# A change to a kernel

A Trainium2 kernel in raw Bass. Each change is traced through the code before it is run; then its result is given, and at the end why.

## The inputs

From the reference program:

~~~python
kernel_name = 'mk_lm_tower_d1_tok_ids1024_r4_835627'
~~~

The reference program's inputs, by name, type and shape:

~~~text
x: int32 [4, 512]
L0_tok_weight: float32 [256, 50257]
L0_tok_bias: float32 [256]
L0_attn_Wq: float32 [256, 128]
L0_attn_Wk: float32 [256, 128]
L0_attn_Wv: float32 [256, 256]
L0_attn_Wgk1: float32 [256, 16]
L0_attn_Wgk2: float32 [16, 128]
L0_attn_bgk2: float32 [128]
L0_attn_Wg: float32 [256, 256]
L0_attn_gnw: float32 [16]
L0_attn_Wo: float32 [256, 256]
L0_ffn_wq: float32 [256, 256]
L0_ffn_wk: float32 [256, 256]
L0_ffn_wv: float32 [256, 256]
L0_ffn_wo: float32 [256, 256]
L0_ffn_w_router: float32 [256, 8]
L0_ffn_wg: float32 [8, 256, 704]
L0_ffn_wu: float32 [8, 256, 704]
L0_ffn_wd: float32 [8, 704, 256]
L0_ffn_g1: float32 [256]
L0_ffn_g2: float32 [256]
~~~

## The kernel

This version passes the check below. Parts that the changes do not touch are left out, as marked.

~~~python
from contextlib import ExitStack
import numpy as np
import concourse.bass as bass
from concourse import mybir
ALU = mybir.AluOpType
ACT = mybir.ActivationFunctionType
AX = mybir.AxisListType
F32 = mybir.dt.float32
F16 = mybir.dt.float16
I32 = mybir.dt.int32
P = 128
B, T, D = 4, 512, 256
KC = D // P
TT = T // P
NT = B * TT
H = 16
DK, DV = 8, 16
# ... lines 18 to 21 left out
UH, U = 8, B * H // 8
VW = UH * (HD + 1) + 32 - (HD + 1)
ST = 64
X, HID, TOP = 8, 704, 2
HC = [(c * P, min(P, HID - c * P)) for c in range(-(-HID // P))]
XT = (NT * P * TOP + X * (P - 1)) // P
ROWS = XT * P
# ... lines 29 to 32 left out
def shape_constants():
    i = np.arange(P)
    inv = 1.0 / 10000.0 ** (np.arange(0, HD, 2, dtype=np.float32) / HD)
    ang = np.einsum("i,j->ij", np.arange(T, dtype=np.float32), inv)
    cos = np.cos(np.concatenate([ang, ang], -1)).astype(np.float32)
    sin = np.sin(np.concatenate([ang, ang], -1)).astype(np.float32)
    sin[:, :HD // 2] *= -1
    tile = lambda a: np.ascontiguousarray(a.reshape(TT, P, HD).transpose(1, 0, 2).reshape(P, -1))
    gate = np.ones(T, np.float32)
    gate[::SUB] = 0
    rows = H * DK
    e_reset = np.ones((X, NT), np.float32)
    e_reset[:, 0] = 0
    f = lambda a: np.ascontiguousarray(a, np.float32)
    parts = [
        ("ident", f(np.eye(P))),
        ("upto", f(i[:, None] <= i[None, :])),
        ("before", f(i[:, None] < i[None, :])),
        ("ones", f(np.ones((P, P)))),
        ("cos", tile(cos)), ("sin", tile(sin)),
        ("powers", f(np.broadcast_to(np.float32(-0.5), (P, TT * H)))),
        ("rank8", f(np.broadcast_to(X - np.arange(X), (P, X)))),
        ("ereset", f(np.broadcast_to(e_reset.reshape(-1), (P, X * NT)))),
# ... lines 56 to 62 stand in the diff
        ("subreset", f(np.broadcast_to(gate, (P, T)))),
        ("headblock", f(np.arange(rows)[:, None] // DK == np.arange(H * DV)[None, :] // DV)),
        ("headmean", f((heads[:, None] == heads[None, :]) / DV)),
        ("headmask", f((np.arange(rows)[:, None] // DK) % HPG == np.arange(HPG)[None, :])),
    ]
    half = [
        ("ident16", np.eye(P)),
        ("future_k", np.where(i[None, :] > i[:, None], NEVER, 0)),
        ("future_q", np.where(i[:, None] > i[None, :], NEVER, 0)),
    ]
    return packed(parts), packed(first), packed([(n, a.astype(np.float16)) for n, a in half])
def packed(parts):
    at, where = 0, {}
    for name, a in parts:
        where[name] = (at, a.shape[1])
        at += a.shape[1]
    return np.ascontiguousarray(np.concatenate([a for _, a in parts], 1)), where
UNROLL = True
CONST, CONST_FIRST, CONST_HALF = shape_constants()
class Arena:
    def __init__(self, tensor, words):
        self.tensor, self.words, self.at = tensor, words, 0
    def take(self, *shape, dtype=F32):
        n = int(np.prod(shape))
        words = n if dtype != F16 else n // 2
        assert self.at + words <= self.words, (self.at, words, self.words)
        ap = self.tensor[:, self.at:self.at + words]
        self.at += words
        if dtype != F32:
            ap = ap.bitcast(dtype)
        if len(shape) > 1:
            names = "abcd"[:len(shape)]
            ap = ap.rearrange(f"p ({' '.join(names)}) -> p {' '.join(names)}",
                              **{k: v for k, v in zip(names, shape)})
        return ap
def spread(ap, axis, n):
    ap = ap.unsqueeze(axis)
    shape = list(ap.shape)
    shape[axis] = n
    return ap.broadcast_to(shape)
def nds(t):
    return bass.ds(t, 1)
# ... lines 105 to 112 left out
    def __init__(self, eng, sem, base=0):
        self.eng, self.sem, self.base, self.n = eng, sem, base, 0
    def after(self, ins):
        self.n += 1
        ins.then_inc(self.sem, 1)
        self.eng.wait_ge(self.sem, self.base + self.n)
def linear_attention(nc, ctx, s):
    ar = Arena(s.scratch, s.scratch_words)
# ... lines 121 to 147 left out
    ps, c = s.psum, s.const
    oT = lambda k: ps[:, 4 + k, :]
    v_of = lambda t: vz[:, t, :, 0:4:3, :]
    names = ["h", "mv", "rstd", "xn", "xTp", "xT", "z1p", "z1", "gkp", "qp", "kp", "vp", "v", "gp", "th", "sg", "zb",
             "lsig", "ls", "dout", "exps", "kst", "qx", "ksTp", "ksT", "ap", "att", "used", "sp", "sadd", "oT", "sq",
             "msp", "ln", "rinv", "og", "yp", "dve", "act", "pool"]
    sem = {n: ctx.enter_context(nc.semaphore("gla_" + n)) for n in names}
    block = ctx.enter_context(nc.Block())
    @block.gpsimd
    def _(eng):
        eng.wait_ge(s.const_in, 32)
        o = Order(eng, sem["pool"])
        for b in range(B):
            eng.wait_ge(sem["mv"], b + 1)
            if b:
                eng.wait_ge(sem["xn"], b * TT)
            o.after(eng.tensor_scalar(rstd, mv[:, :, 1], 1e-5, None, ALU.add))
            eng.tensor_tensor(rstd, rstd, c("powers")[:, 0:TT], ALU.pow).then_inc(sem["rstd"], 1)
            if b == 0:
                s.gather_tokens(eng, range(TT, NT))
    @block.sync
    def _(eng):
        s.load_attention_weights(eng)
    @block.scalar
    def _(eng):
        eng.wait_ge(s.const_in, 32)
        o = Order(eng, sem["act"])
        def x_and_low_rank(b):
            for k in range(KC):
                eng.wait_ge(sem["xTp"], b * KC + k + 1)
# ... lines 178 to 211 left out
        for b in range(B):
# ... lines 213 to 218 left out
            if b + 1 < B:
                x_and_low_rank(b + 1)
            one_over_rms(b)
    @block.tensor
    def _(eng):
        eng.wait_ge(s.const_in, 32)
        def transposes(b):
            for k in range(KC):
# ... lines 227 to 230 left out
                m.then_inc(sem["xTp"], 1)
# ... lines 232 to 255 left out
        def chunks(b):
# ... lines 257 to 277 left out
            for t in range(TT):
# ... lines 279 to 284 left out
                for g in range(G):
                    eng.wait_ge(sem["att"], b * TT * G + t * G + g + 1)
                    for j in (0, 2, 1, 3):
                        pair = (g * HPG + j) // 2
                        rows = slice(32 * (pair % 4), 32 * (pair % 4) + 32)
                        m = eng.matmul(ps[rows, 4 + pair // 4, cols],
# ... lines 291 to 315 left out
        for b in range(B):
            chunks(b)
            eng.wait_ge(sem["att"], (b + 1) * TT * G)
            if b + 1 < B:
                transposes(b + 1)
            mean_squares(b)
            if b + 1 < B:
# ... lines 323 to 325 left out
    @block.vector
    def _(eng):
# ... lines 328 to 332 left out
        def moments(b):
            hb = s.h[:, b * TT:(b + 1) * TT, :]
            eng.wait_ge(s.rows_in[b], 16 * TT)
            o.after(eng.tensor_tensor(hb, hb, spread(s.tok_bias, 1, TT), ALU.add))
# ... lines 337 to 347 left out
        def layernorm(b):
            eng.wait_ge(sem["mv"], b + 1)
            eng.wait_ge(sem["rstd"], b + 1)
            if b:
                eng.wait_ge(sem["xTp"], b * KC)
# ... lines 353 to 355 left out
        def gate_bias(b):
            eng.wait_ge(sem["gkp"], b + 1)
            eng.tensor_scalar(zb, ps[:, 7, :], s.bgk2, None, ALU.add).then_inc(sem["zb"], 1)
        def queries_and_keys(b):
# ... lines 360 to 362 left out
            eng.tensor_tensor_scan(ls, c("subreset"), zb, 0.0, ALU.mult, ALU.add).then_inc(sem["ls"], 1)
# ... lines 364 to 393 left out
        def gate(b):
            for k in range(KC):
                eng.wait_ge(sem["th"], b * KC + k + 1)
                eng.scalar_tensor_tensor(sg[:, k, :], th, 1.0, ps[:, 6 + k, :], ALU.add, ALU.mult)\
                   .then_inc(sem["sg"], 1)
                eng.wait_ge(sem["sg"], b * KC + k + 1)
        def chunks(b):
            for t in range(TT):
                for g in range(G):
# ... lines 403 to 406 left out
                    eng.tensor_tensor(att[:, g, :, :], ps[:, g, :].rearrange("p (j n) -> p j n", j=HPG),
                                      spread(c("upto"), 1, HPG), ALU.mult).then_inc(sem["att"], 1)
                    if g == 1 and t < TT - 1:
# ... lines 410 to 412 left out
                        if t:
                            o.after(m)
                            m = eng.scalar_tensor_tensor(state[:, (t + 1) % 2, :], state[:, t % 2, :],
                                                         dec[:, t:t + 1], dstate, ALU.mult, ALU.add)
                        m.then_inc(sem["sadd"], 1)
                        eng.wait_ge(sem["sadd"], b * (TT - 1) + t + 1)
                if b + 1 < B and t == 1:
                    moments(b + 1)
                if b + 1 < B and t == 2:
# ... lines 422 to 427 left out
        def add_outputs(b):
            for i in range(2):
                eng.wait_ge(sem["yp"], b * 2 + i + 1)
                hh = s.h[:, b * TT + 2 * i:b * TT + 2 * i + 2, :]
                eng.tensor_tensor(hh, hh, ps[:, 4 + i, :].rearrange("p (t d) -> p t d", t=2),
                                  ALU.add).then_inc(sem["h"], 1)
# ... lines 434 to 436 left out
        for b in range(B):
# ... lines 438 to 442 left out
            if b + 1 < B:
                gate_bias(b + 1)
            normalise(b)
        add_outputs(B - 1)
def softmax_attention(nc, ctx, s):
    ar = Arena(s.scratch, s.scratch_words)
# ... lines 449 to 465 left out
    stats, mv, rn = ar.take(TT, 6), ar.take(B, TT, 2), ar.take(B, 2, TT)
# ... lines 467 to 469 left out
    ps, c = s.psum, s.const
    OUT, TAIL, MAXB, STK = 3, 4, 5, 7
    at = {0: 0, 1: 4, 3: 7, 2: 8}
# ... lines 473 to 475 left out
    sem = {n: ctx.enter_context(nc.semaphore("att_" + n)) for n in names}
    block = ctx.enter_context(nc.Block())
    has_next = lambda u: u + 1 < U
    new_sequence = lambda u: u >= 0 and u % 2 == 0 and u // 2 + 1 < B
    closing = lambda u: u >= 2 and u % 2 == 0
    routing_turn = lambda u: u >= 3 and u % 2
    @block.gpsimd
    def _(eng):
        o = Order(eng, sem["pool"])
        def split(n):
            eng.wait_ge(sem[f"w{n % 2}"], 16 * (n // 2 + 1))
            w, w16 = stage[:, n % 2, :], (s.wg, s.wu)[n % 2]
            o.after(eng.tensor_scalar(w, w, W_SCALE, None, ALU.mult))
            o.after(eng.tensor_copy(w16[:, n // 2, 0, :], w))
            eng.tensor_tensor(w16[:, n // 2, 1, :], w, w16[:, n // 2, 0, :], ALU.subtract).then_inc(sem["split"], 1)
        def norm_factors(b):
            eng.wait_ge(sem["mv"], b + 1)
            eng.tensor_scalar(rn[:, b, 0, :], mv[:, b, :, 1], 1e-5, None, ALU.add).then_inc(sem["pool"], 1)
            eng.tensor_scalar(rn[:, b, 1, :], mv[:, b, :, 1], 1.0 + 1e-6, 1e-11, ALU.mult, ALU.add)\
               .then_inc(sem["pool"], 1)
            o.n += 2
            eng.wait_ge(sem["pool"], o.n)
            r = rn[:, b].rearrange("p a t -> p (a t)")
            eng.tensor_tensor(r, r, c("powers")[:, 0:2 * TT], ALU.pow).then_inc(sem["rn"], 1)
        def rms_factors(b):
            eng.wait_ge(sem["ssq"], (b + 1) * TT)
            o.after(eng.tensor_scalar(r2, ssq, 1.0 / D, 1e-6, ALU.mult, ALU.add))
            eng.tensor_tensor(r2, r2, c("powers")[:, 0:TT], ALU.pow).then_inc(sem["r2"], 1)
        chunks = iter(range(2 * X * KC))
        def splits(n):
            for _ in range(n):
                split(next(chunks))
        norm_factors(0)
        for u in range(-1, U):
            splits(1 if u in (-1, U - 1) else 2)
            if new_sequence(u):
                norm_factors(u // 2 + 1)
            splits(1 if u in (-1, U - 1) else 2)
            if closing(u):
                rms_factors(u // 2 - 1)
        rms_factors(B - 1)
    @block.sync
    def _(eng):
        def store_tokens(b):
            eng.wait_ge(sem["n2"], (b + 1) * TT)
            eng.dma_start(s.tokens[b * TT * P:(b + 1) * TT * P, :].rearrange("(t p) d -> p t d", p=P),
                          s.n2[:, b * TT:(b + 1) * TT, :]).then_inc(s.tokens_out, 16)
        for n in range(2 * X * KC):
            if n >= 2:
                eng.wait_ge(sem["split"], n - 1)
            eng.dma_start(stage[:, n % 2, :], s.wgu_dram[n % 2][n // 2]).then_inc(sem[f"w{n % 2}"], 16)
            if n in (18, 26):
                store_tokens((n - 18) // 8)
        store_tokens(2)
        for b in range(3):
            eng.wait_ge(s.tokens_out, 16 * (b + 1))
            eng.wait_ge(sem["nTp"], (b + 1) * KC)
            for n in (2 * b, 2 * b + 1):
                s.load_down(eng, n)
        store_tokens(3)
    @block.scalar
    def _(eng):
# ... lines 538 to 541 left out
        def v_and_high(u, t):
# ... lines 543 to 554 left out
            eng.activation(two(sq[:, t, :, 0:2 * HD]), spread(q, 2, 2), ACT.Copy, scale=HD ** -0.5)\
               .then_inc(sem["hi"], 1)
            eng.activation(two(sk[:, t, :, 0:3 * HD])[:, :, 0:3:2, :], spread(k, 2, 2), ACT.Copy)\
# ... lines 558 to 643 left out
        for k in range(KC):
            tail_out("oT", B - 1, k)
        squares(B - 1)
        for k in range(KC):
            tail_out("nT", B - 1, k)
    @block.tensor
    def _(eng):
        eng.wait_ge(s.att_w_in, s.att_w_n)
        def n1_up(b, k):
# ... lines 653 to 655 left out
            elif b:
# ... lines 657 to 684 left out
        def max_scores(u, t, hs):
            eng.wait_ge(sem["stT"], 2 * (u * TT + t + 1))
            for h in hs:
# ... lines 688 to 692 left out
                rows, bank = slice(h % 2 * ST, (h % 2 + 1) * ST), MAXB + n % 2
                eng.matmul(ps[:, bank, 0:(t + 1) * P], qT[rows, u % 2, h // 2, t * P:(t + 1) * P],
                           kT[rows, u % 2, h // 2, 0:(t + 1) * P], start=True, stop=True)
                eng.matmul(ps[:, bank, t * P:(t + 1) * P], s.ident16, s.future_k,
                           start=False, stop=True, skip_group_check=True).then_inc(sem["mp"], 1)
        def shifted_q(u, ts):
            for t in ts:
                eng.wait_ge(sem["neg"], u * TT + t + 1)
                if t == 0:
                    eng.wait_ge(sem["stT"], 2 * (u + 1) * TT)
                    eng.wait_ge(sem["n1T"], min((u + 1) // 2 + 1, B) * KC)
# ... lines 704 to 709 left out
        def scores(u, h):
            n = u * UH + h
            rows = slice((h % 2) * ST, (h % 2 + 1) * ST)
            if n:
                eng.wait_ge(sem["exp"], n)
            spot = lambda kt, w: ps[:, at[kt] // 4, at[kt] % 4 * P:(at[kt] % 4 + w) * P]
            for kt in range(TT):
                eng.matmul(spot(kt, TT - kt), kT[rows, u % 2, h // 2, kt * P:(kt + 1) * P],
                           qT[rows, u % 2, h // 2, kt * P:T], start=kt != 3, stop=True, skip_group_check=True)
# ... lines 719 to 721 left out
        def weighted_values(u, h):
# ... lines 723 to 726 left out
            for kt in range(TT):
                m = eng.matmul(ps[32 * j:32 * j + 32, OUT, kt * P:T],
                               va[:, u % 2, kt, h * (HD + 1):h * (HD + 1) + 32],
                               pT[:, n % 2, at[kt] * P:(at[kt] + TT - kt) * P],
# ... lines 731 to 735 left out
                eng.wait_ge(sem["on"], quad)
# ... lines 737 to 740 left out
            eng.wait_ge(sem["on"], 4 * (b + 1))
# ... lines 742 to 767 left out
        def turn(u):
            last = (u - 3) // 2
# ... lines 770 to 794 left out
            if routing_turn(u):
                eng.wait_ge(sem["on"], 2 * u)
                n2_up(last, 0)
# ... lines 798 to 802 left out
            if routing_turn(u):
                n2_up(last, 1)
# ... lines 805 to 807 left out
            if u >= 0:
                if closing(u):
                    eng.wait_ge(sem["g"], (u // 2 - 1) * 2 + 1)
                if routing_turn(u):
                    eng.wait_ge(sem["nT"], (last + 1) * KC)
# ... lines 813 to 818 left out
                eng.wait_ge(sem["on"], 2 * u + 1)
                output_projection(u // 2 - 1, 1)
            if routing_turn(u):
                eng.wait_ge(sem["on"], 2 * u + 1)
                router(last)
# ... lines 824 to 834 left out
            if has_next(u):
                if u >= 0:
                    eng.wait_ge(sem["on"], 2 * u + 1)
                if closing(u):
                    eng.wait_ge(sem["g"], (u // 2) * 2)
                if routing_turn(u):
                    eng.wait_ge(sem["lg"], last + 1)
# ... lines 842 to 848 left out
        eng.wait_ge(sem["lg"], B - 1)
        queries_back(2 * U - 1)
        for k in range(KC):
            heads_up(B - 1, k)
        for i in range(2):
            if i:
                eng.wait_ge(sem["g"], (B - 1) * 2 + 1)
            output_projection(B - 1, i)
        eng.wait_ge(sem["g"], B * 2)
        for k in range(KC):
            n2_up(B - 1, k)
        router(B - 1)
    @block.vector
    def _(eng):
# ... lines 863 to 879 left out
        def normalised(b, factor, out, done):
            for t in range(TT):
                eng.tensor_scalar(out[:, t, :], s.h[:, b * TT + t, :], mv[:, b, t, 0:1], rn[:, b, factor, t:t + 1],
                                  ALU.subtract, ALU.mult).then_inc(sem[done], 1)
# ... lines 884 to 886 left out
        def rotate(u, t):
# ... lines 888 to 893 left out
            o.after(eng.tensor_tensor(v3(qk[:, t % 2]), qkp, spread(cos, 1, 2 * UH), ALU.mult))
            o.after(eng.tensor_tensor(v3(rot)[:, :, 0:half], qkp[:, :, half:HD], spread(sin[:, 0:half], 1, 2 * UH),
                                      ALU.mult))
            eng.tensor_tensor(v3(rot)[:, :, half:HD], qkp[:, :, 0:half], spread(sin[:, half:HD], 1, 2 * UH),
                              ALU.mult).then_inc(sem["qkr"], 1)
            eng.wait_ge(sem["qkr"], n + 1)
            eng.tensor_tensor(qk[:, t % 2], qk[:, t % 2], rot, ALU.add).then_inc(sem["rope"], 1)
# ... lines 901 to 922 left out
        def divided(quad):
# ... lines 924 to 930 left out
            eng.tensor_tensor(hq, out[:, :, :, 0:HD], spread(rden, 3, HD), ALU.mult).then_inc(sem["on"], 1)
            eng.wait_ge(sem["on"], quad + 1)
# ... lines 933 to 935 left out
        def add_attention(b, i):
# ... lines 937 to 939 left out
            eng.tensor_tensor(x2, x2, ps[:, TAIL, :].rearrange("p (t d) -> p t d", t=2), ALU.add)\
               .then_inc(sem["g"], 1)
            eng.wait_ge(sem["g"], b * 2 + i + 1)
        def n2_and_h(b):
            hb = s.h[:, b * TT:(b + 1) * TT, :]
            o.after(eng.tensor_tensor(hb, hb, x, ALU.add))
# ... lines 946 to 1003 left out
        for u in range(2):
            o.after(eng.memset(va[:, u, :, UH * (HD + 1):VW], 0.0))
            o.after(eng.memset(vh[:, u, :, :, HD:HD + 1], 1.0))
        rmsnormed(0)
        for u in range(-1, U):
            turn(u)
        divided(2 * U - 1)
        layernormed(B - 1)
        for i in range(2):
            add_attention(B - 1, i)
        n2_and_h(B - 1)
        logits(B - 1)
def routing(nc, ctx, s):
    ar = Arena(s.scratch, s.scratch_words)
    ar.at = s.wd_words
    tx = lambda: ar.take(NT, X)
    eq, one1, one2, lg2, both, pref, tot = (tx() for _ in range(7))
    m1, m2, pick, w1s, w2s = (ar.take(NT) for _ in range(5))
    incl, excl, tot_e = ar.take(X, NT), ar.take(X, NT), ar.take(X, NT)
# ... lines 1023 to 1033 stand in the diff
    sem = {n: ctx.enter_context(nc.semaphore("route_" + n)) for n in names}
    block = ctx.enter_context(nc.Block())
    @block.vector
    def _(eng):
        o = Order(eng, sem["dve"])
        eng.wait_ge(s.tokens_out, 16 * 3)
        for n in range(DQ - 1, STAGES, DQ):
            eng.memset(s.stage[HC[-1][1]:P, n, DC - 1, :], 0.0).then_inc(sem["pad"], 1)
        thirds = iter(range(DQ - 1, X * DQ, DQ))
        def low_parts(k):
            for _ in range(k):
                n = next(thirds)
                eng.wait_ge(sem["hi"], n + 1)
                eng.scalar_tensor_tensor(s.wd[:, n * DC:(n + 1) * DC, 1, :], s.stage[:, n % STAGES], W_SCALE,
                                         s.wd[:, n * DC:(n + 1) * DC, 0, :], ALU.mult, ALU.subtract)\
                   .then_inc(sem["lo_dve"], 1)
        def first_of_the_largest(values, top, onehot):
            o.after(eng.tensor_reduce(top, values, AX.X, ALU.max))
            o.after(eng.tensor_tensor(eq, values, spread(top, 2, X), ALU.is_equal))
            o.after(eng.tensor_tensor(eq, eq, spread(c("rank8"), 1, NT), ALU.mult))
            o.after(eng.tensor_reduce(pick, eq, AX.X, ALU.max))
            o.after(eng.tensor_tensor(onehot, eq, spread(pick, 2, X), ALU.is_equal))
        lg = s.logits[:, :, :]
        first_of_the_largest(lg, m1, one1)
        o.after(eng.scalar_tensor_tensor(lg2, one1, -3e38, lg, ALU.mult, ALU.add))
        first_of_the_largest(lg2, m2, one2)
        eng.tensor_tensor(both, one1, one2, ALU.add).then_inc(sem["both"], 1)
# ... lines 1061 to 1063 left out
        o.after(eng.tensor_scalar(w1s, w2s, 1.0, None, ALU.add))
        o.after(eng.reciprocal(s.w[:, 0, :], w1s))
        o.after(eng.tensor_tensor(s.w[:, 1, :], w2s, s.w[:, 0, :], ALU.mult))
        eng.wait_ge(sem["cnt"], 1)
        o.after(eng.tensor_copy(pref, ps[:, 0, 0:NT * X].rearrange("p (t e) -> p t e", e=X)))
        o.after(eng.tensor_copy(tot_e, ps[:, 1, 0:NT * X].rearrange("p (t e) -> p e t", e=X)))
        o.after(eng.tensor_tensor_scan(incl.rearrange("p e t -> p (e t)"), c("ereset"),
                                       tot_e.rearrange("p e t -> p (e t)"), 0.0, ALU.mult, ALU.add))
        o.after(eng.tensor_tensor(excl, incl, tot_e, ALU.subtract))
        o.after(eng.tensor_scalar(tiles_i, incl[:, :, NT - 1], P - 1.0, None, ALU.add))
        o.after(eng.tensor_scalar(tiles_i, tiles_i, 7, None, ALU.arith_shift_right))
        o.after(eng.tensor_copy(n_t, tiles_i))
        o.after(eng.tensor_tensor_scan(end_t, c("ones")[:, 0:X], n_t, 0.0, ALU.mult, ALU.add))
        o.after(eng.tensor_tensor(cmp_t, spread(end_t, 1, XT), spread(c("count")[:, 0:XT], 2, X), ALU.is_le))
        o.after(eng.tensor_reduce(own, cmp_t, AX.X, ALU.add))
        o.after(eng.tensor_scalar(s.expert[:, :], own, X - 1.0, None, ALU.min))
        o.after(eng.tensor_tensor(n_t, end_t, n_t, ALU.subtract))
        o.after(eng.tensor_scalar(n_t, n_t, float(P), None, ALU.mult))
        o.after(eng.tensor_tensor(excl, excl, spread(n_t, 2, NT), ALU.add))
        o.after(eng.tensor_tensor(pref, pref, excl.rearrange("p e t -> p t e"), ALU.add))
# ... lines 1084 to 1091 stand in the diff
        o.after(eng.tensor_tensor(in_tile, spread(c("count")[:, 0:XT], 1, TOP * NT), spread(flat(col), 2, XT),
# ... lines 1093 to 1106 stand in the diff
        def high_parts(ns):
            for n in ns:
                eng.wait_ge(s.down_in[n % STAGES], 16 * DC * (n // STAGES + 1))
                if n % DQ == DQ - 1 and n < STAGES:
                    eng.wait_ge(sem["pad"], n // DQ + 1)
                st, hi = s.stage[:, n % STAGES], s.wd[:, n * DC:(n + 1) * DC, 0, :]
                if n % DQ < DQ - 1:
                    eng.activation(st, st, ACT.Copy, scale=W_SCALE).then_inc(sem["scaled"], 1)
                    eng.wait_ge(sem["scaled"], n // DQ * (DQ - 1) + n % DQ + 1)
                    eng.activation(hi, st, ACT.Copy).then_inc(sem["hi"], 1)
                else:
                    eng.activation(hi, st, ACT.Copy, scale=W_SCALE).then_inc(sem["hi"], 1)
        high_parts(range(4))
        eng.wait_ge(sem["e"], 1)
        eng.activation(w2s, w2s, ACT.Exp).then_inc(sem["we"], 1)
        high_parts(range(4, X * DQ))
    @block.gpsimd
    def _(eng):
        for n in range(X * DQ):
            if n % DQ < DQ - 1:
                eng.wait_ge(sem["hi"], n + 1)
                eng.tensor_tensor(s.wd[:, n * DC:(n + 1) * DC, 1, :], s.stage[:, n % STAGES],
                                  s.wd[:, n * DC:(n + 1) * DC, 0, :], ALU.subtract).then_inc(sem["lo_pool"], 1)
    @block.tensor
    def _(eng):
        eng.wait_ge(sem["both"], 1)
# ... lines 1133 to 1143 stand in the diff
        for n in range(STAGES, X * DQ):
            x, q = divmod(n - STAGES, DQ)
            if q == DQ - 1:
                eng.wait_ge(sem["lo_dve"], x + 1)
            else:
                eng.wait_ge(sem["lo_pool"], x * (DQ - 1) + q + 1)
            s.load_down(eng, n)
def experts(nc, ctx, s):
    ar = Arena(s.scratch, s.scratch_words)
    ar.at = s.wd_words
    xin = ar.take(2, D)
    hid = ar.take(2, HID)
    y = ar.take(2, D)
    xT = ar.take(2, 2, KC, P, dtype=F16)
    hT = ar.take(2, len(HC), P, dtype=F16)
    HH = HID // 2
    PRODUCTS = ((0, 0), (0, 1), (1, 0))
    ps, c = s.psum, s.const
# ... lines 1162 to 1168 stand in the diff
        pairs = (XT - 5) // 2
        with eng.Fori(0, pairs) as i:
            tile(2 * i + 3, 1, i + 3)
# ... lines 1172 to 1194 stand in the diff
            eng.wait_ge(sem[f"x{r}"], 16 * nth)
            for k in range(KC):
                m = eng.transpose(ps[:, 6, k * P:(k + 1) * P], xin[:, r, k * P:(k + 1) * P], c("ident"))
            m.then_inc(sem["xTp"], 1)
        def down(j, e, first=False):
            eng.wait_ge(sem["hT"], j + 1)
            if not first:
                eng.wait_ge(sem["y"], j)
            n = 0
            for q, (_, size) in enumerate(HC):
                for a, b in PRODUCTS:
                    n += 1
                    m = eng.matmul(ps[:, 7, 0:D], hT[0:size, a, q, :],
                                   s.wd[0:size, bass.ds(e * len(HC) + q, 1), b, :].rearrange("p a n -> p (a n)"),
                                   start=n == 1, stop=n == 3 * len(HC))
            m.then_inc(sem["yp"], 1)
# ... lines 1211 to 1219 stand in the diff
            for u in range(2):
                if not first:
                    eng.wait_ge(sem["hid"], 2 * j - 1 + u)
                for which, w in enumerate((s.wg, s.wu)):
                    n = 0
                    for k in range(KC):
                        for a, b in PRODUCTS:
                            n += 1
                            m = eng.matmul(ps[:, 2 * u + which, 0:HH], xT[:, r, a, k, :],
                                           w[:, bass.ds(e * KC + k, 1), b, u * HH:(u + 1) * HH]
                                           .rearrange("p a n -> p (a n)"), start=n == 1, stop=n == 3 * KC)
                m.then_inc(sem["gp"], 1)
# ... lines 1232 to 1247 stand in the diff
    chunk = lambda n: ps[:, 4:6, :].rearrange("p a (q n) -> p (a q) n", n=P)[:, 0:n, :]
    @block.scalar
    def _(eng):
        def x_high(j, r):
            eng.wait_ge(sem["xTp"], j + 1)
            eng.activation(xT[:, r, 0, :, :], ps[:, 6, 0:D].rearrange("p (k n) -> p k n", k=KC), ACT.Copy)\
               .then_inc(sem["xTh"], 1)
        def tile(j, r, nth, first=False, last=False):
            if first:
                x_high(0, 0)
            for u in range(2):
                eng.wait_ge(sem["gp"], 2 * j + u + 1)
                eng.activation(hid[:, r, u * HH:(u + 1) * HH], ps[:, 2 * u, 0:HH], ACT.Silu, scale=1 / W_SCALE)\
                   .then_inc(sem["sil"], 1)
            if not last:
                x_high(j + 1, 1 - r)
            eng.wait_ge(sem["hTp"], j + 1)
            if not first:
                eng.wait_ge(sem["yp"], j)
            eng.activation(hT[:, 0, 0:full, :], chunk(full), ACT.Copy).then_inc(sem["hTh"], 1)
            eng.activation(hT[0:rest, 0, full, :], chunk(full + 1)[0:rest, full, :], ACT.Copy).then_inc(sem["hTh"], 1)
        turns(tile, eng)
    @block.vector
    def _(eng):
        def x_low(j, r):
            eng.wait_ge(sem["xTh"], j + 1)
            eng.tensor_tensor(xT[:, r, 1, :, :], ps[:, 6, 0:D].rearrange("p (k n) -> p k n", k=KC), xT[:, r, 0, :, :],
                              ALU.subtract).then_inc(sem["xT"], 1)
        def result(j, r, stored):
            eng.wait_ge(sem["yp"], j + 1)
            if not isinstance(stored, int) or stored > 0:
                eng.wait_ge(sem[f"out{r}"], 16 * stored)
            eng.tensor_scalar(y[:, r, :], ps[:, 7, 0:D], 1 / W_SCALE, None, ALU.mult).then_inc(sem["y"], 1)
        def tile(j, r, nth, first=False, last=False):
            if first:
                x_low(0, 0)
            for u in range(2):
                eng.wait_ge(sem["sil"], 2 * j + u + 1)
                half = hid[:, r, u * HH:(u + 1) * HH]
                eng.scalar_tensor_tensor(half, ps[:, 2 * u + 1, 0:HH], 1 / W_SCALE, half, ALU.mult, ALU.mult)\
                   .then_inc(sem["hid"], 1)
            if not last:
                x_low(j + 1, 1 - r)
            if not first:
                result(j - 1, 1 - r, nth - 2)
            eng.wait_ge(sem["hTh"], 2 * j + 2)
            eng.tensor_tensor(hT[:, 1, 0:full, :], chunk(full), hT[:, 0, 0:full, :], ALU.subtract)\
               .then_inc(sem["lo4"], 1)
            eng.tensor_tensor(hT[0:rest, 1, full, :], chunk(full + 1)[0:rest, full, :], hT[0:rest, 0, full, :],
                              ALU.subtract).then_inc(sem["hT"], 1)
            if last:
                result(j, r, j // 2)
        turns(tile, eng)
# ... lines 1301 to 1332 stand in the diff
    pass
def build(nc, a, out):
    s = Shared()
    with ExitStack() as ctx:
        sb = lambda name, shape, dt=F32: ctx.enter_context(nc.sbuf_tensor(name, shape, dt))
        sem = lambda name: ctx.enter_context(nc.semaphore(name))
        s.psum = ctx.enter_context(nc.psum_tensor("psum", [P, 8, 512], F32))
        s.h = sb("h", [P, NT, D])
        s.scratch_words = 17536
        s.scratch = sb("scratch", [P, s.scratch_words])
        tables = {}
        def table_views(tile, packed_tables):
            for name, (at, n) in packed_tables[1].items():
                tables[name] = tile[:, at:at + n]
        const = sb("const", [P, CONST[0].shape[1]])
        const_half = sb("const_half", [P, CONST_HALF[0].shape[1]], F16)
        table_views(const, CONST)
        table_views(const_half, CONST_HALF)
        s.const = lambda name: tables[name]
        s.ids = sb("ids", [P, NT], I32)
        s.table = a["table"]
        s.n2 = sb("n2", [P, NT, D])
        w3 = lambda name, n: sb(name, [P, KC, n])
        early = Arena(s.n2[:, :, :].rearrange("p t d -> p (t d)"), NT * D)
        s.gwq, s.gwk, s.wgk1, s.wvg, s.gwo = (early.take(KC, n) for n in (P, P, LOW, 2 * D, D))
        s.wgk2 = early.take(P)
        s.wg, s.wu = (sb(n, [P, X * KC, 2, HID], F16) for n in ("w_gate", "w_up"))
        s.wd_words = X * len(HC) * D
        s.wd = s.scratch[:, 0:s.wd_words].bitcast(F16).rearrange("p (q a n) -> p q a n", a=2, n=D)
        s.wgu_dram = [a[n].rearrange("x (k p) n -> (x k) p n", p=P) for n in ("wg", "wu")]
        s.stage = s.n2[:, 0:3 * TT, :].rearrange("p (n i) d -> p n i d", i=DC)
        s.down_in = [sem(f"down_in{n}") for n in range(STAGES)]
        def load_down(eng, n):
            x, q = divmod(n, DQ)
            for i in range(DC):
                h0, size = HC[q * DC + i]
                eng.dma_start(s.stage[0:size, n % STAGES, i, :], a["wd"][x, h0:h0 + size, :])\
# ... lines 1370 to 1378 stand in the diff
        const_first = early.take(CONST_FIRST[0].shape[1])
        table_views(const_first, CONST_FIRST)
        s.bgk2_t = sb("bgk2", [P, 1]); s.bgk2 = s.bgk2_t[:, :]
        s.gnw_t = sb("gnw", [P, 1]); s.gnw_half = s.gnw_t[:, :]
        s.ids_in, s.const_in, s.gla_w_in, s.vec_in = sem("ids_in"), sem("const_in"), sem("gla_w_in"), sem("vec_in")
        s.rows_in = [sem(f"rows_in{b}") for b in range(B)]
        s.gla_w_n, s.vec_n = 16 * 7, 16 * 3 + 1
        s.logits = sb("logits", [P, NT, X])
        s.wqkv, s.wo, s.wr = w3("wqkv", 3 * D), w3("wo", D), w3("wr", X)
        s.g1_t = sb("g1", [P, KC]); s.g1 = s.g1_t[:, :]
        s.g2_t = sb("g2", [P, D]); s.g2 = s.g2_t[:, :]
        s.ident16, s.future_k, s.future_q = (tables[n] for n in ("ident16", "future_k", "future_q"))
        s.att_w_in = sem("att_w_in")
        s.att_w_n = 16 * 8 + 1
        kc = lambda name: a[name].rearrange("(k p) n -> p k n", p=P)
        def gather_tokens(eng, tiles):
            for t in tiles:
                eng.indirect_dma_start(out=s.h[:, t, :], out_offset=None, in_=s.table,
                                       in_offset=bass.IndirectOffsetOnAxis(ap=s.ids[:, t:t + 1], axis=0))\
# ... lines 1398 to 1407 left out
        block = nc.Block()
        with block:
            @block.gpsimd
            def _(eng):
                eng.wait_ge(s.ids_in, 16)
                s.gather_tokens(eng, range(TT))
            @block.sync
            def _(eng):
                eng.dma_start(s.ids[:, :], a["ids"]).then_inc(s.ids_in, 16)
                eng.dma_start(const[:, :], a["const"]).then_inc(s.const_in, 16)
                eng.dma_start(s.gnw_half, a["gnw"]).then_inc(s.vec_in, 16)
                eng.dma_start(s.tok_bias, a["tok_bias"].partition_broadcast(P)).then_inc(s.vec_in, 16)
                eng.dma_start(s.bgk2, a["bgk2"]).then_inc(s.vec_in, 16)
                eng.dma_start(const_first, a["const_first"]).then_inc(s.const_in, 16)
                eng.dma_start(s.wgk1[:, :, :], kc("Wgk1")).then_inc(s.gla_w_in, 16)
                eng.dma_start(s.wgk2[0:LOW, :], a["Wgk2"]).then_inc(s.gla_w_in, 16)
                eng.dma_start(s.gwq[:, :, :], kc("Wq")).then_inc(s.gla_w_in, 16)
                eng.dma_start(s.gwk[:, :, :], kc("Wk")).then_inc(s.gla_w_in, 16)
                eng.dma_start(s.wvg[:, :, 0:D], kc("Wv")).then_inc(s.gla_w_in, 16)
                eng.dma_start(s.wvg[:, :, D:2 * D], kc("Wg")).then_inc(s.gla_w_in, 16)
                eng.dma_start(s.gwo[:, :, :], kc("Wo")).then_inc(s.gla_w_in, 16)
            @block.vector
            def _(eng):
                eng.wait_ge(s.vec_in, 48)
                eng.tensor_scalar(s.gnw_half, s.gnw_half, 0.5, None, ALU.mult).then_inc(s.vec_in, 1)
# ... lines 1433 to 1442 left out
def kernel(**inputs):
# ... lines 1444 to 1458 left out
    src["gnw"] = np.tile(src["gnw"], P // DV).reshape(P, 1)
# ... lines 1460 to 1462 left out
    for name, v in src.items():
        v = np.ascontiguousarray(v)
        arrays["in_" + name] = v
        aps[name] = nc.dram_tensor("in_" + name, list(v.shape), mybir.dt.from_np(v.dtype), kind="ExternalInput").ap()
    out = nc.dram_tensor("out_y", [NT * P, D], F32, kind="ExternalOutput").ap()
    build(nc, aps, out)
    r = run(nc, [arrays], core_ids=[0])
    return r.results[0]["out_y"].reshape(B, T, D)
~~~

## The check

Each version is built for the chip and then run in the instruction-level simulator with its race detector on. The run must end, and the outputs must be finite and agree with the reference within bounds. A version can fail by a data race, a semaphore race, a deadlock, NaN or inf, wrong values, a read of memory that it has not written, or a refusal by the build. The simulator fills memory that was never written with NaN and refuses most reads of bytes that still belong to an earlier tile.

## Change 1, to the kernel above

~~~diff
--- before.py
+++ after.py
@@ -56,7 +56,8 @@
         ("xreset", f(np.broadcast_to(np.float32([0] + [1] * (X - 1)), (P, X)))),
         ("eps", f(np.full((P, 1), 1e-5))), ("eps6", f(np.full((P, 1), 1e-6))), ("eps11", f(np.full((P, 1), 1e-11))),
         ("count", f(np.broadcast_to(i, (P, P)))),
-        ("token", f(i[:, None] + P * np.arange(NT)[None, :])),
+        ("token1", f(i[:, None] + P * np.arange(NT)[None, :] + 1)),
+        ("spare1", f(i[:, None] + P * (TOP * NT + np.arange(XT)[None, :]) + 1)),
     ]
     heads = i // DV
     first = [
@@ -1023,11 +1024,11 @@
     n_t, end_t = ar.take(X), ar.take(X)
     free = Arena(s.wqkv[:, :, :].rearrange("p k n -> p (k n)"), KC * 3 * D)
     slot, col, row = ar.take(TOP, NT), ar.take(TOP, NT), ar.take(TOP, NT)
-    col_i = ar.tensor[:, ar.at:ar.at + TOP * NT].bitcast(I32).rearrange("p (i t) -> p i t", i=TOP)
-    ar.at += TOP * NT
+    slot_i, col_i = (ar.take(TOP * NT).bitcast(I32).rearrange("p (i t) -> p i t", i=TOP) for _ in range(2))
     in_row = ar.take(TOP * NT, P, dtype=F16)
     in_tile = free.take(TOP * NT, XT, dtype=F16)
     cmp_t, own = free.take(XT, X), free.take(XT)
+    token1, second, spare = (free.take(XT) for _ in range(3))
     tiles_i = ar.tensor[:, ar.at:ar.at + X].bitcast(I32)
     ps, c = s.psum, s.const
     names = ["both", "cnt", "in", "src", "e", "we", "dve", "pad", "scaled", "hi", "lo_dve", "lo_pool"]
@@ -1084,8 +1085,8 @@
         for i, onehot in enumerate((one1, one2)):
             o.after(eng.tensor_tensor(lg2, onehot, pref, ALU.mult))
             o.after(eng.tensor_reduce(slot[:, i, :], lg2, AX.X, ALU.add))
-        o.after(eng.tensor_copy(s.slots[:, :, :], slot))
-        o.after(eng.tensor_scalar(col_i, s.slots[:, :, :], 7, None, ALU.arith_shift_right))
+        o.after(eng.tensor_copy(slot_i, slot))
+        o.after(eng.tensor_scalar(col_i, slot_i, 7, None, ALU.arith_shift_right))
         o.after(eng.tensor_copy(col, col_i))
         o.after(eng.scalar_tensor_tensor(row, col, -float(P), slot, ALU.mult, ALU.add))
         flat = lambda a: a.rearrange("p i t -> p (i t)")
@@ -1093,14 +1094,20 @@
                                   ALU.is_equal))
         for i in range(TOP):
             part = slice(i * NT, (i + 1) * NT)
-            o.after(eng.tensor_tensor(in_tile[:, part], in_tile[:, part], spread(c("token"), 2, XT), ALU.mult))
+            o.after(eng.tensor_tensor(in_tile[:, part], in_tile[:, part], spread(c("token1"), 2, XT), ALU.mult))
         for n in range(0, TOP * NT, 8):
             m = eng.tensor_tensor(in_row[:, n:n + 8, :], spread(c("count"), 1, 8), spread(flat(row)[:, n:n + 8], 2, P),
                                   ALU.is_equal)
             m.then_inc(sem["in"], 1)
         low_parts(2)
         eng.wait_ge(sem["src"], 1)
-        o.after(eng.tensor_copy(s.source[:, :], ps[:, 2, 0:XT]))
+        o.after(eng.tensor_copy(token1, ps[:, 2, 0:XT]))
+        o.after(eng.tensor_tensor(token1, token1, ps[:, 3, 0:XT], ALU.add))
+        o.after(eng.tensor_scalar(s.source[:, :], token1, -1.0, 0.0, ALU.add, ALU.max))
+        o.after(eng.tensor_scalar(second, ps[:, 3, 0:XT], 0.0, float(NT * P), ALU.is_gt, ALU.mult))
+        o.after(eng.scalar_tensor_tensor(second, token1, -1.0, second, ALU.add, ALU.add))
+        o.after(eng.scalar_tensor_tensor(spare, token1, 0.0, c("spare1"), ALU.is_equal, ALU.mult))
+        o.after(eng.tensor_tensor(s.target[:, :], second, spare, ALU.add))
         low_parts(X - 4)
     @block.scalar
     def _(eng):
@@ -1133,11 +1140,11 @@
         rhs = both.rearrange("p t e -> p (t e)")
         eng.matmul(ps[:, 0, 0:NT * X], c("before"), rhs, start=True, stop=True)
         eng.matmul(ps[:, 1, 0:NT * X], c("ones"), rhs, start=True, stop=True).then_inc(sem["cnt"], 1)
-        last = TOP * NT - 1
-        for n in range(last + 1):
+        for n in range(TOP * NT):
             if n % 8 == 0:
                 eng.wait_ge(sem["in"], n // 8 + 1)
-            m = eng.matmul(ps[:, 2, 0:XT], in_row[:, n, :], in_tile[:, n, :], start=n == 0, stop=n == last)
+            m = eng.matmul(ps[:, 2 + n // NT, 0:XT], in_row[:, n, :], in_tile[:, n, :],
+                           start=n % NT == 0, stop=n % NT == NT - 1)
         m.then_inc(sem["src"], 1)
     @block.sync
     def _(eng):
@@ -1162,7 +1169,6 @@
     names = ["x0", "x1", "xTp", "xTh", "xT", "gp", "sil", "hid", "hTp", "hTh", "lo4", "hT", "yp", "y", "out0", "out1"]
     sem = {n: ctx.enter_context(nc.semaphore("exp_" + n)) for n in names}
     block = ctx.enter_context(nc.Block())
-    rows = lambda dram, j: dram[bass.ds(j * P, P), :]
     def turns(tile, eng):
         for j in range(3):
             tile(j, j % 2, (j + 1) // 2 + 1, first=j == 0)
@@ -1172,23 +1178,24 @@
             tile(2 * i + 4, 0, i + 3)
         for j in range(2 * pairs + 3, XT):
             tile(j, j % 2, (j + 1) // 2 + 1, last=j == XT - 1)
-    @block.sync
-    def _(eng):
-        def tile(j, r, nth, first=False, last=False):
-            eng.wait_ge(sem["y"], j + 1)
-            eng.dma_start(rows(s.results, j), y[:, r, :]).then_inc(sem[f"out{r}"], 16)
-        turns(tile, eng)
-        for r in range(2):
-            eng.wait_ge(sem[f"out{r}"], 16 * ((XT + 1 - r) // 2))
     @block.gpsimd
     def _(eng):
         eng.wait_ge(s.tokens_out, 16 * B)
-        for j in range(XT):
-            if j >= 2:
-                eng.wait_ge(sem["xTp"], j - 1)
+        def gather(j):
             eng.indirect_dma_start(out=xin[:, j % 2, :], out_offset=None, in_=s.tokens,
                                    in_offset=bass.IndirectOffsetOnAxis(ap=s.source[:, j:j + 1], axis=0))\
                .then_inc(sem[f"x{j % 2}"], 16)
+        gather(0)
+        gather(1)
+        for j in range(XT):
+            if j + 2 < XT:
+                eng.wait_ge(sem["xTp"], j + 1)
+                gather(j + 2)
+            eng.wait_ge(sem["y"], j + 1)
+            eng.indirect_dma_start(out=s.results, out_offset=bass.IndirectOffsetOnAxis(ap=s.target[:, j:j + 1], axis=0),
+                                   in_=y[:, j % 2, :], in_offset=None).then_inc(sem[f"out{j % 2}"], 16)
+        for r in range(2):
+            eng.wait_ge(sem[f"out{r}"], 16 * ((XT + 1 - r) // 2))
     @block.tensor
     def _(eng):
         def load(r, nth):
@@ -1211,9 +1218,7 @@
         def expert(j):
             return eng.value_load(s.expert[0:1, bass.ds(j, 1)], min_val=0, max_val=X - 1)
         def tile(j, r, nth, first=False, last=False):
-            if not held:
-                held.append(expert(j - 1) if not first else None)
-            before, e = held.pop(), expert(j)
+            e = expert(j)
             if first:
                 load(0, 1)
             eng.wait_ge(sem["xT"], j + 1)
@@ -1232,16 +1237,13 @@
             if not last:
                 load(1 - r, nth)
             if not first:
-                down(j - 1, before, first=isinstance(j, int) and j == 1)
+                down(j - 1, expert(j - 1), first=isinstance(j, int) and j == 1)
             eng.wait_ge(sem["hid"], 2 * j + 2)
             for q, (h0, n) in enumerate(HC):
                 m = eng.transpose(ps[0:n, 4 + q // 4, (q % 4) * P:(q % 4 + 1) * P], hid[:, r, h0:h0 + n], c("ident"))
             m.then_inc(sem["hTp"], 1)
             if last:
                 down(j, e)
-            elif r and not isinstance(j, int):
-                held.append(e)
-        held = []
         turns(tile, eng)
     full = HID // P
     rest = HC[-1][1]
@@ -1301,32 +1303,28 @@
 def combine(nc, ctx, s, out):
     ar = Arena(s.scratch, s.scratch_words)
     got = ar.take(NT * TOP, D)
-    names = ["y"]
-    sem = {n: ctx.enter_context(nc.semaphore("comb_" + n)) for n in names}
-    back = [ctx.enter_context(nc.semaphore(f"comb_back{i}")) for i in range(NT)]
-    done = ctx.enter_context(nc.semaphore("comb_done"))
+    summed, done = (ctx.enter_context(nc.semaphore("comb_" + n)) for n in ("summed", "done"))
+    back = [ctx.enter_context(nc.semaphore(f"comb_back{b}")) for b in range(B)]
     block = ctx.enter_context(nc.Block())
     out_t = out.rearrange("(t p) d -> p t d", p=P)
-    @block.gpsimd
+    results = s.results[0:TOP * NT * P, :].rearrange("(n p) d -> p n d", p=P)
+    @block.vector
     def _(eng):
         for t in range(NT):
+            if t % TT == 0:
+                eng.wait_ge(back[t // TT], 16 * TOP)
             for i in range(TOP):
-                eng.indirect_dma_start(
-                    out=got[:, t * TOP + i, :], out_offset=None, in_=s.results,
-                    in_offset=bass.IndirectOffsetOnAxis(ap=s.slots[:, i, t:t + 1], axis=0)).then_inc(back[t], 16)
-    @block.vector
-    def _(eng):
-        for t in range(NT):
-            eng.wait_ge(back[t], 16 * TOP)
+                eng.scalar_tensor_tensor(s.h[:, t, :], got[:, i * NT + t, :], s.w[:, i, t:t + 1], s.h[:, t, :],
+                                         ALU.mult, ALU.add).then_inc(summed, 1)
+                eng.wait_ge(summed, t * TOP + i + 1)
+    @block.sync
+    def _(eng):
+        for b in range(B):
             for i in range(TOP):
-                m = eng.scalar_tensor_tensor(s.h[:, t, :], got[:, t * TOP + i, :], s.w[:, i, t:t + 1], s.h[:, t, :],
-                                             ALU.mult, ALU.add)
-                m.then_inc(sem["y"], 1)
-                eng.wait_ge(sem["y"], t * TOP + i + 1)
-    @block.sync
-    def _(eng):
+                n = i * NT + b * TT
+                eng.dma_start(got[:, n:n + TT, :], results[:, n:n + TT, :]).then_inc(back[b], 16)
         for t in range(0, NT, 2):
-            eng.wait_ge(sem["y"], (t + 2) * TOP)
+            eng.wait_ge(summed, (t + 2) * TOP)
             eng.dma_start(out_t[:, t:t + 2, :], s.h[:, t:t + 2, :]).then_inc(done, 16)
         eng.wait_ge(done, 16 * NT // 2)
 class Shared:
@@ -1370,9 +1368,9 @@
                    .then_inc(s.down_in[n % STAGES], 16)
         s.load_down = load_down
         s.tokens = nc.dram_tensor("tokens", [NT * P, D], F32).ap()
-        s.source = sb("source", [P, XT], I32)
-        s.results = nc.dram_tensor("results", [ROWS, D], F32).ap()
-        s.slots, s.expert = sb("slots", [P, TOP, NT], I32), sb("expert", [P, XT], I32)
+        s.source, s.target = (sb(n, [P, XT], I32) for n in ("source", "target"))
+        s.results = nc.dram_tensor("results", [(TOP * NT + XT) * P, D], F32).ap()
+        s.expert = sb("expert", [P, XT], I32)
         w_choice = sb("w_choice", [P, TOP, NT]); s.w = w_choice[:, :, :]
         s.tokens_out = sem("tokens_out")
         s.tok_bias = early.take(D)
~~~

### Trace

1. Hunks in order.
 - Constants: `token` becomes `token1` (16 columns, values +1); `spare1` is new (39 columns).
 - Routing arena: `slot_i` is new; `token1`, `second` and `spare` are taken from `free`.
 - Slot arithmetic uses `slot_i` instead of `s.slots`.
 - The routing tail writes `s.source` and the new `s.target`, from PSUM banks 2 and 3.
 - Routing matmuls are split over banks 2 and 3.
 - Experts: the `rows` helper and the sync block go; gpsimd gathers and also scatters `y` to `s.results`.
 - Experts, TensorE: `held` goes; `expert(j - 1)` is loaded again.
 - Combine: sync makes plain loads, vector sums, semaphores `summed`, `done` and `back[b]`.
 - Build: `s.target` is added, `s.slots` removed, `results` enlarged.

2. Numbers. NT = 16, TOP = 2, and XT = (4096 + 1016) // 128 = 39. `results` has (32 + 39) * 128 = 9088 rows.

3. Space.
 - `free` holds 2*3*256 = 1536 words: 624 + 312 + 39 + 3*39 = 1092, which fits.
 - The routing arena starts at 8*6*256 = 12288 of 17536, leaving 5248. Takes: 896 + 80 + 384 + 16 + 96 + 64 + 2048 + 8 = 3592, which fits.
 - SBUF, with HD = 16 (8 units of 8 heads over 4 sequences fill D = 256). The old const is 995 words = 3980 bytes. h 16384 + scratch 70144 + n2 16384 + w_gate/w_up 90112 + const 3980 + wqkv, wo, wr 8256 + const_half 768 + logits 512 + ids 64 + source, expert, slots, w_choice 568 + g1, g2, bgk2, gnw 1040 = 208212. The change adds 156 + 156 - 128 = 184, giving 208396. The Trainium skill's SBUF page gives about 208 KiB usable, 212992 bytes. Left-out lines could hold small tensors, but 184 bytes is a small step.

4. Does fp16 hold the new token numbers? `token1` peaks at 127 + 128*15 + 1 = 2048, and fp16 holds every integer up to 2048. `in_tile` carries 0/1 times that value. A slot (row, tile) is hit by at most one (token, choice), so the matmul sum has one nonzero term. Exact.

5. Matmul groups. For n = 0..15 the output is `ps[:, 2, 0:XT]`, start at 0, stop at 15; for n = 16..31 it is bank 3, start at 16, stop at 31. Different banks, so neither start clears the other's bits. Waits on `in` run 1, 1, .., 4 at n = 0, 8, 16, 24, and DVE makes four increments. `src` sits on the last bank 3 matmul. Is bank 2 finished then? The tensor engine page says matmuls start and complete in program order, so yes. PE writes nothing further in this block, so DVE's reads of banks 2 and 3 meet no write.

6. Routing tail by hand.
 - First choice of token 5: ps2 = 6, ps3 = 0, token1 = 6, source = 5; second = 0, then 6 - 1 + 0 = 5; spare = 0; target = 5.
 - Second choice of token 2047: ps3 = 2048, source 2047, second = 2048 + 2047 = 4095, target 4095.
 - Empty slot, partition 127, tile 38: token1 = 0, source = max(-1, 0) = 0, second = -1, spare = 127 + 128*70 + 1 = 9088, target 9087, the last row.
 - All within 9088 rows. Each instruction takes at most one PSUM tensor, and every one is under `o.after`, which waits its own completion, so each read of `token1`, `second` and `spare` follows its write. Float results going to I32 use the same form as `s.expert`. Legal.

7. `slot_i` is written by `tensor_copy(slot_i, slot)` before the shift reads it. Its 32 words are separate from `col_i`, because two `take` calls yield two regions. The printed uses of `s.slots` are all changed; uses in left-out lines cannot be seen.

8. Are scatter indices unique? First choices fill 0..2047 once each, second choices 2048..4095, and empty slots have their own row by (partition, tile). The DMA page's warning on repeated destinations therefore does not apply within one DMA. Scatters 36 and 37, and 37 and 38, may be in flight together, since no gather stands between them and `y >= j + 2` does not require scatter j to have landed. Their rows are disjoint, so real bytes do not collide. A detector that counted each scatter as touching all of `results` would object; nothing printed says it does.

9. gpsimd order, tested for deadlock. PE tile 0 loads x0 (gather 0), then x1 (gather 1). gpsimd waits `xTp >= 1`, gathers 2, then waits `y >= 1`. That comes from `result(0)` in vector's tile 1, after PE's `down(0)` in tile 1. Before that, PE tile 1 calls `load(0, 2)`, needing x0 = 32: gather 2, already issued. In a middle trip, PE tile 20 loads tile 21, whose gather is issued in gpsimd's trip 19, after its trip 18 wait `y >= 19`, meaning `result(18)`, made in vector's tile 19. That needs PE's `down(18)` in tile 19, already past, and `x_low(20)`, whose load was in tile 19. No cycle. In the end trips j = 37 and 38 only the scatter remains; `result(38)` is called under `last`, giving y = 39. Closed.

10. Buffers. Gather j+2 overwrites `xin[:, j % 2]` after `xTp >= j + 1`, when PE has read it. `y[:, r]` is rewritten by `result(m)` only after `out{r} >= 16*(m//2)`, meaning scatter m-2 has landed. For m = 2 (tile 3, nth = 3) the wait is 16. Because of that wait, two scatters never share `out{r}` in flight; the x semaphores are likewise serialised by `xTp`. The final waits are 320 and 304: 20 even and 19 odd scatters.

11. TensorE. Without `held`, the calls are `e = expert(j)` and, as an argument of the call of `down`, `expert(j - 1)`. The loads read `s.expert`, which is constant in this block. In the last tile, `down(j, e)` still uses its own loaded value. Static loads rise from 12 to 13, as integer tiles already loaded both. The value passed is the same: at tile 2i+4, j - 1 = 2i+3.

12. Combine. `results[0:4096]` viewed as `p n d` puts row i*2048 + t*128 + p at n = i*16 + t, matching step 6. Sync issues two loads per b on `back[b]`, and vector waits 32, which needs both in full. n for b = 3, i = 1 is 28..31. Vector reads `got[:, i * NT + t, :]`, the same index. `summed` reaches 32; sync's final wait for t = 14 is 32. Eight stores give done = 128 = 16*16//2. All 4096 rows were written in step 6, so nothing unwritten is read.

13. Experts no longer registers a sync function. Does sync then start combine early, reading `results` or overwriting `wd` through `got`? Combine's sync has no wait of its own before its loads, so the ordering must be the block's closing barrier over all engines. The code already leans on block ends: softmax's sync loads `stage` in the scratch arena without a wait after linear attention used it. Whether an engine without a function joins is builder behaviour and not shown; it stays a residual risk.

14. Forecast. Arithmetic, counts, space and waits close. The riskiest new access is sync's load of `results` into `got`. Its line is gpsimd's `eng.wait_ge(sem[f"out{r}"], 16 * ((XT + 1 - r) // 2))` followed by the block end. A residual race rests on the barrier's coverage and on how indirect scatters are tracked. A pass is the likelier result.

Verdict before the run: it passes the check (chance of passing: 82 in 100).

### Result

The version passed the check.

## Why change 1 passed

A near version failed with a data race:

~~~text
RaceCondition: Single-core race (core 0)
WRITE(results) without proper synchronization with prior op WRITE(results) that updates exp_out0 to 304, but this WRITE only waited on exp_out0 >= 288. Both are SDMA packets (numbered per (queue, engine) ring, over the whole run, in the order their producers registered them): prior is packet #91 on SWDGE queue 0 (qPoolDynamic) engine 0; current is packet #92 on SWDGE queue 0 (qPoolDynamic) engine 0: same ring (engine 0), but no packet from #91 up to (not including) #92 carries DMB or WB, and a bit on the later packet itself orders nothing before it. Remedy: DMB or WB on the earlier packet (or  [cut]
[cut]
~~~

From that version to this one:

~~~diff
--- before.py
+++ after.py
@@ -58,5 +58,5 @@
         ("count", f(np.broadcast_to(i, (P, P)))),
         ("token1", f(i[:, None] + P * np.arange(NT)[None, :] + 1)),
-        ("spare1", f(i[:, None] + TOP * NT * P + 1)),
+        ("spare1", f(i[:, None] + P * (TOP * NT + np.arange(XT)[None, :]) + 1)),
     ]
     heads = i // DV
@@ -1107,5 +1107,5 @@
         o.after(eng.tensor_scalar(second, ps[:, 3, 0:XT], 0.0, float(NT * P), ALU.is_gt, ALU.mult))
         o.after(eng.scalar_tensor_tensor(second, token1, -1.0, second, ALU.add, ALU.add))
-        o.after(eng.tensor_scalar(spare, token1, 0.0, c("spare1"), ALU.is_equal, ALU.mult))
+        o.after(eng.scalar_tensor_tensor(spare, token1, 0.0, c("spare1"), ALU.is_equal, ALU.mult))
         o.after(eng.tensor_tensor(s.target[:, :], second, spare, ALU.add))
         low_parts(X - 4)
@@ -1308,5 +1308,5 @@
     block = ctx.enter_context(nc.Block())
     out_t = out.rearrange("(t p) d -> p t d", p=P)
-    results = s.results.rearrange("(n p) d -> p n d", p=P)
+    results = s.results[0:TOP * NT * P, :].rearrange("(n p) d -> p n d", p=P)
     @block.vector
     def _(eng):
@@ -1370,5 +1370,5 @@
         s.tokens = nc.dram_tensor("tokens", [NT * P, D], F32).ap()
         s.source, s.target = (sb(n, [P, XT], I32) for n in ("source", "target"))
-        s.results = nc.dram_tensor("results", [(TOP * NT + 1) * P, D], F32).ap()
+        s.results = nc.dram_tensor("results", [(TOP * NT + XT) * P, D], F32).ap()
         s.expert = sb("expert", [P, XT], I32)
         w_choice = sb("w_choice", [P, TOP, NT]); s.w = w_choice[:, :, :]
~~~

The easiest place to break is gpsimd's scatter of `y` into `s.results`. Before scatters 37 and 38, with no gather in between, it waits only `sem["y"] >= j + 1`, which says nothing about scatter j-1. `result(m)` waits `16 * (m // 2)` on `out{r}`, so when scatter m is issued, scatter m-2 is known to have landed, but for m = 37 and 38 scatter m-1 is not. Two scatters can be in flight, so their rows must be disjoint.

Filled slots are: each (choice, token) pair owns one row below 4096. Empty slots are kept apart by `P * (TOP * NT + np.arange(XT)[None, :])`: partition p of tile j gets row 4096 + 128j + p, and `results` has (32 + 39) * 128 rows to hold them.

The near version had `TOP * NT * P` with no tile term, so an empty slot of partition p went to row 4096 + p from every tile. Its message shows a WRITE(results) against a prior WRITE(results) that brings `exp_out0` to 304, with only 288 awaited. 304 is the nineteenth even scatter, j = 36; the later write knows of j = 34 only, so it is likely scatter 37. The rule, from the message and the DMA page: the same ring alone does not order two writes to the same bytes; a barrier bit on the earlier packet or a completion wait does.

On a chip. No chip run of this version is shown, and a pass in the simulator leaves that open.

The trace in hindsight. The forecast was right. Step 8 decided it: "empty slots have their own row by (partition, tile)" is what the near version lacks.

One detail of step 5 is false: `n // 8 + 1` makes the waits on `in` 1, 2, 3, 4 at n = 0, 8, 16, 24, not "1, 1, .., 4"; the four increments still meet them. Recounted: XT = 39, 9088 rows, last target 9087, `free` 1092 of 1536 words, arena 3592 of 5248, final waits 320 and 304, `summed` 32, `done` 128.

The pass settles, for the checker, step 8's doubt whether a scatter counts as touching all of `results`, and step 13's doubt about the block end; neither rests on printed lines. Step 3's total leans on left-out tensors and step 7 on unseen uses of `s.slots`; the pass closes both. Step 10's `out{r}` wait covers scatter m-2 only, as step 8 allowed.

To carry over. When gathers are replaced by scatters with several in flight, check that the rows for unused slots differ between those scatters as well as within one, or that each waits for the earlier one's completion semaphore.
